# GRU, hyperbolic, attention and MLP message passing on a dense graph

A Trainium2 kernel in raw Bass, and a series of changes to it. Each change is traced through the code, then its result is given.

The kernel runs eight passes over a 4096-node graph, each in eight blocks of 512 destination nodes: a GRU pass, a hyperbolic pass, an attention pass and five MLP rounds. The sync engine streams every block's adjacency in eight chunks through `ring`, and the tensor engine accumulates each block into one of two `acc` banks, issuing the small matmuls of the block before as slots between the chunks. The scalar engine copies sums out of PSUM and evaluates activations, the vector engine does the elementwise work, norms and the softmax apart from its Exp and sums, and both share the temporaries `t`. The engines are ordered only by counting semaphores such as `agg_copied`, `mm_done`, `dve_part`, `nodes_ready` and `out_ready`, whose wait values are computed from pass and block. Inside the vector engine, `Steps` waits on `dve_steps` after dependent instructions.

## The inputs

The reference program's inputs, by name, type and shape:

~~~text
x: float32 [4096, 128]
adj: float32 [4096, 4096]
L0_gnn_W_msg: float32 [128, 128]
L0_gnn_b_msg: float32 [128]
L0_gnn_W_ih: float32 [384, 128]
L0_gnn_W_hh: float32 [384, 128]
L0_gnn_b_ih: float32 [384]
L0_gnn_b_hh: float32 [384]
L1_gnn_embed: float32 [128, 128]
L1_gnn_layer: float32 [256, 128]
L1_gnn_embed_bias: float32 [128]
L1_gnn_layer_bias: float32 [128]
L2_gnn_H_v: float32 [128, 1]
L3_gnn_v_node_feats: float32 [4096, 128]
L3_gnn_uv_W1: float32 [128, 128]
L3_gnn_uv_b1: float32 [128]
L3_gnn_uv_W2: float32 [128, 128]
L3_gnn_uv_b2: float32 [128]
L3_gnn_uv_W3: float32 [128, 128]
L3_gnn_uv_b3: float32 [128]
L3_gnn_vu_W1: float32 [128, 128]
L3_gnn_vu_b1: float32 [128]
L3_gnn_vu_W2: float32 [128, 128]
L3_gnn_vu_b2: float32 [128]
L3_gnn_vu_W3: float32 [128, 128]
L3_gnn_vu_b3: float32 [128]
~~~

## The kernel

This version passes the check below.

~~~python
import concourse.bass as bass
from concourse import mybir
from contextlib import ExitStack
FP32 = mybir.dt.float32
ALU = mybir.AluOpType
ACT = mybir.ActivationFunctionType
AX = mybir.AxisListType
N, F = 4096, 128
P = 128
TILES = N // P
BW = 512
BLOCKS = N // BW
QT = BW // P
CHUNKS = TILES // QT
NEG = -1e9
EPS = 1e-7
MAX_TANH = 1.0 - 1e-6
LN_EPS = 1e-5
SLOPE = 0.01
GRU, HYPER, ATTN, MLP0, ROUNDS = 0, 1, 2, 3, 5
PASSES = MLP0 + ROUNDS
SMALL = {GRU: 6, HYPER: 6, ATTN: 1}
(W_MSG, W_IH, W_HH, W_EMBED, W_TOP, W_BOT, W_UV, W_VU, W_ALL) = (0, 1, 4, 7, 8, 9, 10, 13, 16)
(C_MSG, C_IH, C_HH, C_UV, C_VU, C_ALL) = (0, 1, 4, 7, 9, 11)
R_EMBED, R_LAYER, R_HV, R_UV, R_VU, R_ALL = range(6)
class Steps:
    def __init__(self, engine, sem):
        self.engine, self.sem, self.n = engine, sem, 0
    def then(self, instruction):
        self.n += 1
        instruction.then_inc(self.sem, 1)
        self.engine.wait_ge(self.sem, self.n)
    def restart(self):
        self.engine.sem_clear(self.sem)
        self.n = 0
def small_before(layer, b):
    at = {GRU: 0, HYPER: SMALL[GRU] * BLOCKS, ATTN: (SMALL[GRU] + SMALL[HYPER]) * BLOCKS,
          PASSES - 1: (SMALL[GRU] + SMALL[HYPER] + SMALL[ATTN]) * BLOCKS}[layer]
    return b * SMALL.get(layer, 1) + at
def build(nc, adj, x_nodes, x_feats, weights, columns, rows, out):
    with ExitStack() as ctx:
        def sb(name, *shape):
            return ctx.enter_context(nc.sbuf_tensor(name, [P, *shape], FP32))
        def sem(name):
            return ctx.enter_context(nc.semaphore(name))
        ring = sb("ring", CHUNKS, QT, BW)
        nodes = [sb(f"nodes{i}", TILES, F) for i in range(4)]
        x_in, x_gru, lifted, top_part = nodes
        x_hyper, x_attn = x_gru, lifted
        rounds = [x_attn, x_in, x_gru, x_in, x_gru]
        written = [x_in, x_gru, x_in, x_gru, None]
        xT = sb("xT", N)
        w = sb("w", W_ALL, P)
        cols = sb("cols", C_ALL)
        bias_rz = sb("bias_rz", 2)
        brow = sb("brow", R_ALL, F)
        ident = sb("ident", P)
        ones = sb("ones", P)
        score = sb("score", TILES)
        x_sq = sb("x_sq", TILES)
        bias_sq = sb("bias_sq", 2)
        aggT = sb("aggT", BW)
        sqT = sb("sqT", BW)
        t = [sb(f"t{i}", BW) for i in range(6)]
        big = sb("big", QT, BW)
        valid = sb("valid", 2, BW)
        mx = sb("mx", QT, BW)
        stats = sb("stats", QT, 6)
        mv = sb("mv", QT, 2)
        s_in = sb("s_in", 2 * QT)
        s_out = sb("s_out", 2 * QT)
        sc = sb("sc", 24, QT)
        acc = ctx.enter_context(nc.psum_tensor("acc", [P, 2, BW], FP32))
        epi = ctx.enter_context(nc.psum_tensor("epi", [P, 6, BW], FP32))
        e = [epi[:, i, :] for i in range(6)]
        adj_loaded = [sem(f"adj_loaded{c}") for c in range(CHUNKS)]
        adj_used = sem("adj_used")
        params_loaded = sem("params_loaded")
        feats_loaded = sem("feats_loaded")
        consts_ready = sem("consts_ready")
        bias_ready = sem("bias_ready")
        agg_copied = sem("agg_copied")
        mm_done = sem("mm_done")
        act_part = sem("act_part")
        dve_part = sem("dve_part")
        gate_lin = sem("gate_lin")
        gate_new = sem("gate_new")
        gate_rz = sem("gate_rz")
        ln_out = sem("ln_out")
        w_copied = sem("w_copied")
        top_copied = sem("top_copied")
        small_asked, small_done = sem("small_asked"), sem("small_done")
        nodes_ready = sem("nodes_ready")
        hidden_lin = sem("hidden_lin")
        max_ready, max_turned = sem("max_ready"), sem("max_turned")
        maxcol_ready, maxrow_ready = sem("maxcol_ready"), sem("maxrow_ready")
        shifted = sem("shifted")
        probs_ready = sem("probs_ready")
        out_ready, out_stored = sem("out_ready"), sem("out_stored")
        dve_steps, pool_steps = sem("dve_steps"), sem("pool_steps")
        SLOTS = {GRU: 5, HYPER: 1, ATTN: 1}
        def mm_before(p, b):
            per = [SLOTS.get(k, 3) for k in range(PASSES)]
            return b * per[p] + sum(per[:p]) * BLOCKS
        block = ctx.enter_context(nc.Block())
        @block.sync
        def _(sp):
            sp.dma_start(w[:, :, :], weights).then_inc(params_loaded, 16)
            sp.dma_start(cols[:, :], columns).then_inc(params_loaded, 16)
            sp.dma_start(brow[:, :, :].rearrange("p r f -> p (r f)"),
                         rows.to_broadcast([P, R_ALL * F])).then_inc(params_loaded, 16)
            def load(g, b, c, first=False):
                if not first:
                    sp.wait_ge(adj_used, (g - 1) * CHUNKS + c + 1)
                sp.dma_start(ring[:, c, :, :], adj[b, c]).then_inc(adj_loaded[c], 16)
            sp.dma_start(x_in[:, 0:QT, :], x_nodes[:, 0:QT, :]).then_inc(feats_loaded, 16)
            for c in range(CHUNKS):
                load(0, 0, c, first=True)
                if c == 0:
                    sp.dma_start(x_in[:, QT:, :], x_nodes[:, QT:, :]).then_inc(feats_loaded, 16)
            sp.dma_start(xT[:, :], x_feats).then_inc(feats_loaded, 16)
            for p in range(PASSES):
                with sp.Fori(0 if p else 1, BLOCKS) as b:
                    for c in range(CHUNKS):
                        load(b + p * BLOCKS, b, c)
            sp.wait_ge(out_stored, 16 * BLOCKS)
        @block.gpsimd
        def _(pool):
            steps = Steps(pool, pool_steps)
            steps.then(nc.gpsimd.memset(ident[:, :], 0.0))
            nc.gpsimd.affine_select(out=ident[:, :], in_=ident[:, :], compare_op=ALU.not_equal,
                                    fill=1.0, base=0, pattern=[[-1, P]],
                                    channel_multiplier=1).then_inc(consts_ready, 1)
            nc.gpsimd.memset(ones[:, :], 1.0).then_inc(consts_ready, 1)
            def store(b):
                pool.wait_ge(out_ready, b + 1)
                nc.gpsimd.dma_start(out[:, bass.ds(b * QT, QT), :],
                                    top_part[:, bass.ds(b * QT, QT), :]).then_inc(out_stored, 16)
            with pool.Fori(0, BLOCKS) as b:
                store(b)
        @block.tensor
        def _(pe):
            def mm(o, lhsT, rhs, start=True, stop=True):
                return nc.tensor.matmul(o, lhsT, rhs, start=start, stop=stop)
            def weight(k):
                return w[:, k, :]
            def gru_msg(b):
                pe.wait_ge(agg_copied, b + 1)
                mm(e[0][:, :], weight(W_MSG), aggT[:, :]).then_inc(mm_done, 1)
            def gru_gates(b):
                pe.wait_ge(act_part, b * 2 + 1)
                feats = xT[:, bass.ds(b * BW, BW)]
                for g in range(2):
                    mm(e[1 + g][:, :], weight(W_IH + g), t[0][:, :], stop=False)
                    mm(e[1 + g][:, :], weight(W_HH + g), feats, start=False)
                mm(e[3][:, :], weight(W_IH + 2), t[0][:, :])
                mm(e[4][:, :], weight(W_HH + 2), feats).then_inc(mm_done, 1)
            def to_nodes(dst, src, done):
                for q in range(QT):
                    last = nc.tensor.transpose(dst[:, q * P:(q + 1) * P],
                                               src[:, q * P:(q + 1) * P], ident[:, :])
                last.then_inc(done, 1)
            def gru_turn(b):
                pe.wait_ge(dve_part, b + 1)
                to_nodes(e[5], t[3], mm_done)
            def gru_turn_back(b):
                pe.wait_ge(ln_out, b + 1)
                to_nodes(e[0], t[4], mm_done)
            def gru_embed(b):
                pe.wait_ge(act_part, b * 2 + 2)
                for k, o in ((W_EMBED, e[1]), (W_TOP, e[2])):
                    for q in range(QT):
                        s = slice(q * P, (q + 1) * P)
                        last = mm(o[:, s], t[5][:, s], weight(k))
                last.then_inc(mm_done, 1)
            def hyper_out(b):
                pe.wait_ge(agg_copied, b + (BLOCKS + 1))
                for q in range(QT):
                    s = slice(q * P, (q + 1) * P)
                    mm(e[0][:, s], aggT[:, s], weight(W_BOT))
                for q in range(QT):
                    last = mm(e[1][:, q:q + 1], sqT[:, q * P:(q + 1) * P], ones[:, 0:1])
                last.then_inc(mm_done, 1)
            def attn_turn(b):
                pe.wait_ge(agg_copied, b + (ATTN * BLOCKS + 1))
                to_nodes(e[4], t[0], mm_done)
            def mlp_slots(r):
                k = (W_UV, W_VU)[r % 2]
                n = r * BLOCKS
                def first(b):
                    pe.wait_ge(agg_copied, b + (MLP0 * BLOCKS + n + 1))
                    mm(e[0][:, :], weight(k), aggT[:, :]).then_inc(mm_done, 1)
                def second(b):
                    pe.wait_ge(dve_part, 2 * b + (BLOCKS + 2 * n + 1))
                    mm(e[1][:, :], weight(k + 1), t[0][:, :]).then_inc(mm_done, 1)
                def third(b):
                    pe.wait_ge(dve_part, 2 * b + (BLOCKS + 2 * n + 2))
                    for q in range(QT):
                        s = slice(q * P, (q + 1) * P)
                        last = mm(e[2][:, s], t[1][:, s], weight(k + 2))
                    last.then_inc(mm_done, 1)
                return {0: first, 2: second, 4: third}
            slots = [{0: gru_msg, 1: gru_gates, 3: gru_turn, 5: gru_turn_back, 6: gru_embed},
                     {0: hyper_out}, {1: attn_turn}]
            slots += [mlp_slots(r) for r in range(ROUNDS)]
            def run_slot(p, b, c):
                if c in slots[p]:
                    slots[p][c](b)
            def aggregate(p, value, b, bank, before, first=False):
                g = b + p * BLOCKS
                for c in range(CHUNKS):
                    if p and first:
                        pe.wait_ge(nodes_ready, (p - 1) * BLOCKS + c + 1)
                    pe.wait_ge(adj_loaded[c], g * 16 + 16)
                    for q in range(QT):
                        j = c * QT + q
                        last = mm(acc[:, bank, :], value[:, j, :], ring[:, c, q, :],
                                  start=j == 0, stop=j == TILES - 1)
                    last.then_inc(adj_used, 1)
                    if before:
                        run_slot(*before, c)
            def attend(b, bank, before):
                pe.wait_ge(max_ready, b + 1)
                to_nodes(e[2], mx[:, 0, :], max_turned)
                pe.wait_ge(maxcol_ready, b + 1)
                to_nodes(e[3], t[1], maxrow_ready)
                for c in range(CHUNKS):
                    pe.wait_ge(probs_ready, b * CHUNKS + (c + 1))
                    for q in range(QT):
                        j = c * QT + q
                        flags = dict(start=j == 0, stop=j == TILES - 1)
                        mm(acc[:, bank, :], x_hyper[:, j, :], ring[:, c, q, :], **flags)
                        last = mm(e[bank][:, :], ones[:, :], ring[:, c, q, :], **flags)
                    last.then_inc(adj_used, 1)
                    if before:
                        run_slot(*before, c)
            pe.wait_ge(params_loaded, 48)
            pe.wait_ge(consts_ready, 2)
            pe.wait_ge(feats_loaded, 48)
            for p in range(PASSES):
                value = [x_in, lifted, x_hyper, *rounds][p]
                def one(b, bank, before, first=False):
                    if p == ATTN:
                        attend(b, bank, before)
                    else:
                        aggregate(p, value, b, bank, before, first)
                if p == ATTN:
                    for c in range(CHUNKS):
                        run_slot(HYPER, BLOCKS - 1, c)
                    one(0, 0, None)
                else:
                    one(0, 0, (p - 1, BLOCKS - 1) if p else None, first=True)
                with pe.Fori(0, (BLOCKS - 2) // 2) as i:
                    for k in (1, 2):
                        one(i * 2 + k, k % 2, (p, i * 2 + (k - 1)))
                one(BLOCKS - 1, (BLOCKS - 1) % 2, (p, BLOCKS - 2))
            for c in range(CHUNKS):
                run_slot(PASSES - 1, BLOCKS - 1, c)
        @block.scalar
        def _(act):
            def aggregated(p, b):
                act.wait_ge(adj_used, (b + p * BLOCKS) * CHUNKS + CHUNKS)
            def temps_free(p, b):
                if 0 < p < PASSES - 1:
                    act.wait_ge(nodes_ready, b + p * BLOCKS)
                elif not isinstance(b, int):
                    act.wait_ge(nodes_ready if p == 0 else out_ready, b)
            def small(layer, b, k, func):
                act.wait_ge(small_asked, small_before(layer, b) + k)
                nc.scalar.activation(s_out[:, :], s_in[:, :], func).then_inc(small_done, 1)
            def gru(b):
                aggregated(GRU, b)
                nc.scalar.activation(aggT[:, :], acc[:, b % 2, :], ACT.Copy).then_inc(agg_copied, 1)
                temps_free(GRU, b)
                act.wait_ge(mm_done, mm_before(GRU, b) + 1)
                nc.scalar.activation(t[0][:, :], e[0][:, :], ACT.Relu,
                                     bias=cols[:, C_MSG:C_MSG + 1]).then_inc(act_part, 1)
                act.wait_ge(mm_done, mm_before(GRU, b) + 2)
                for g in range(2):
                    last = nc.scalar.activation(t[1 + g][:, :], e[1 + g][:, :], ACT.Sigmoid,
                                                bias=bias_rz[:, g:g + 1])
                last.then_inc(gate_rz, 1)
                act.wait_ge(gate_lin, b + 1)
                nc.scalar.activation(t[3][:, :], t[1][:, :], ACT.Tanh,
                                     bias=cols[:, C_IH + 2:C_IH + 3]).then_inc(gate_new, 1)
                small(GRU, b, 1, ACT.Sqrt)
                act.wait_ge(ln_out, b + 1)
                nc.scalar.activation(x_gru[:, bass.ds(b * QT, QT), :].rearrange("p q f -> p (q f)"),
                                     t[4][:, :], ACT.Copy)
                act.wait_ge(mm_done, mm_before(GRU, b) + 4)
                nc.scalar.activation(t[5][:, :], e[0][:, :], ACT.Copy).then_inc(act_part, 1)
                act.wait_ge(mm_done, mm_before(GRU, b) + 5)
                nc.scalar.activation(t[0][:, :], e[1][:, :], ACT.Copy).then_inc(w_copied, 1)
                nc.scalar.activation(top_part[:, bass.ds(b * QT, QT), :].rearrange("p q f -> p (q f)"),
                                     e[2][:, :], ACT.Copy).then_inc(top_copied, 1)
                for k, func in enumerate((ACT.Sqrt, ACT.Ln, ACT.Tanh, ACT.Sqrt, ACT.Ln)):
                    small(GRU, b, k + 2, func)
            def hyper(b):
                aggregated(HYPER, b)
                nc.scalar.activation(aggT[:, :], acc[:, b % 2, :], ACT.Copy)
                nc.scalar.activation(sqT[:, :], acc[:, b % 2, :], ACT.Square).then_inc(agg_copied, 1)
                for k, func in enumerate((ACT.Sqrt, ACT.Tanh, ACT.Sqrt, ACT.Ln, ACT.Tanh, ACT.Sqrt)):
                    small(HYPER, b, k + 1, func)
            def attn(b, before=None):
                for c in range(CHUNKS):
                    act.wait_ge(shifted, b * CHUNKS + (c + 1))
                    nc.scalar.activation(ring[:, c, :, :], ring[:, c, :, :],
                                         ACT.Exp).then_inc(probs_ready, 1)
                    if c == 4 and before is not None:
                        small(ATTN, before, 1, ACT.Sqrt)
            def mlp(r, b):
                p = MLP0 + r
                aggregated(p, b)
                nc.scalar.activation(aggT[:, :], acc[:, b % 2, :], ACT.Copy).then_inc(agg_copied, 1)
                temps_free(p, b)
                for k in range(2):
                    act.wait_ge(mm_done, mm_before(p, b) + (k + 1))
                    c = (C_UV, C_VU)[r % 2] + k
                    nc.scalar.activation(t[2 + k][:, :], e[k][:, :], ACT.Identity,
                                         bias=cols[:, c:c + 1]).then_inc(hidden_lin, 1)
                if p == PASSES - 1:
                    small(p, b, 1, ACT.Sqrt)
            act.wait_ge(params_loaded, 48)
            act.wait_ge(bias_ready, 1)
            gru(0)
            with act.Fori(1, BLOCKS) as b:
                gru(b)
            with act.Fori(0, BLOCKS) as b:
                hyper(b)
            attn(0)
            with act.Fori(1, BLOCKS) as b:
                attn(b, b - 1)
            small(ATTN, BLOCKS - 1, 1, ACT.Sqrt)
            for r in range(ROUNDS - 1):
                with act.Fori(0, BLOCKS) as b:
                    mlp(r, b)
            mlp(ROUNDS - 1, 0)
            with act.Fori(1, BLOCKS) as b:
                mlp(ROUNDS - 1, b)
        @block.vector
        def _(dve):
            v = nc.vector
            steps = Steps(dve, dve_steps)
            then = steps.then
            row = [sc[:, k, :] for k in range(24)]
            A, B, C, R, Q = row[:5]
            HALF = slice(0, QT)
            REST = slice(QT, 2 * QT)
            def at(buffer, b):
                return buffer[:, bass.ds(b * QT, QT), :]
            def tiles(x):
                return x[:, :].rearrange("p (q f) -> p q f", q=QT)
            def per_row(x):
                return x.unsqueeze(2).to_broadcast([P, QT, F])
            def per_feature(k):
                return brow[:, k, :].unsqueeze(1).to_broadcast([P, QT, F])
            def tt(o, a, b, op):
                return v.tensor_tensor(o, a, b, op)
            def ts(o, a, s1, s2, op0, op1=None):
                return v.tensor_scalar(o, a, s1, s2, op0, *([op1] if op1 is not None else []))
            def stt(o, a, s, b, op0, op1):
                return v.scalar_tensor_tensor(o, a, s, b, op0, op1)
            def ask(layer, b, k, instruction):
                instruction.then_inc(small_asked, 1)
                dve.wait_ge(small_done, small_before(layer, b) + k)
            def layernorm(y, o, layer, b, k, done):
                for q in range(QT):
                    last = v.bn_stats(stats[:, q, :], y[:, q, :])
                then(last)
                for q in range(QT):
                    last = v.bn_aggr(mv[:, q, :], stats[:, q, :])
                then(last)
                ask(layer, b, k, ts(s_in[:, HALF], mv[:, :, 1], LN_EPS, None, ALU.add))
                then(v.reciprocal(row[5], s_out[:, HALF]))
                for q in range(QT):
                    last = ts(o[:, q, :], y[:, q, :], mv[:, q, 0:1], row[5][:, q:q + 1],
                              ALU.subtract, ALU.mult)
                done(last)
            def atanh_over(n, o, layer, b, k):
                c, u, lg, small, sq, near = row[6:12]
                then(ts(c, n, MAX_TANH, None, ALU.min))
                ts(u, c, -1.0, 1.0, ALU.mult, ALU.add)
                then(tt(sq, c, c, ALU.mult))
                then(v.reciprocal(u, u))
                ask(layer, b, k, stt(s_in[:, HALF], c, 1.0, u, ALU.add, ALU.mult))
                then(ts(small, sq, 1 / 9, 1 / 7, ALU.mult, ALU.add))
                for term in (1 / 5, 1 / 3, 1.0):
                    then(tt(small, small, sq, ALU.mult))
                    then(ts(small, small, term, None, ALU.add))
                then(tt(small, small, c, ALU.mult))
                then(ts(lg, s_out[:, HALF], 0.5, None, ALU.mult))
                then(tt(small, small, lg, ALU.subtract))
                then(ts(near, c, 0.125, None, ALU.is_lt))
                then(tt(small, small, near, ALU.mult))
                then(tt(lg, lg, small, ALU.add))
                then(v.reciprocal(u, n))
                then(tt(o, lg, u, ALU.mult))
            def mobius(y, root, bias, layer, b, k):
                nu, th, x2, xy, den = row[12:17]
                then(tt(nu, C, root, ALU.mult))
                then(ts(nu, nu, EPS, None, ALU.max))
                ask(layer, b, k, v.tensor_copy(s_in[:, HALF], nu))
                then(v.reciprocal(nu, nu))
                then(tt(th, s_out[:, HALF], C, ALU.mult))
                then(tt(th, th, nu, ALU.mult))
                then(tt(x2, th, th, ALU.mult))
                then(tt(x2, x2, Q, ALU.mult))
                then(stt(xy, th, 2.0, R, ALU.mult, ALU.mult))
                then(ts(xy, xy, 1.0, None, ALU.add))
                then(stt(den, x2, bias_sq[:, bias:bias + 1], xy, ALU.mult, ALU.add))
                then(ts(den, den, EPS, None, ALU.max))
                then(v.reciprocal(den, den))
                then(ts(xy, xy, bias_sq[:, bias:bias + 1], None, ALU.add))
                then(tt(xy, xy, th, ALU.mult))
                then(tt(A, xy, den, ALU.mult))
                then(ts(x2, x2, -1.0, 1.0, ALU.mult, ALU.add))
                then(tt(B, x2, den, ALU.mult))
            def moved(y, o, scratch, bias):
                tt(tiles(o), tiles(y), per_row(A), ALU.mult)
                then(tt(tiles(scratch), per_feature(bias), per_row(B), ALU.mult))
                then(tt(o[:, :], o[:, :], scratch[:, :], ALU.add))
            def gru(b):
                feats = xT[:, bass.ds(b * BW, BW)]
                dve.wait_ge(gate_rz, b + 1)
                then(stt(t[1][:, :], e[4][:, :], cols[:, C_HH + 2:C_HH + 3], t[1][:, :],
                         ALU.add, ALU.mult))
                tt(t[1][:, :], t[1][:, :], e[3][:, :], ALU.add).then_inc(gate_lin, 1)
                dve.wait_ge(gate_new, b + 1)
                then(tt(t[1][:, :], feats, t[3][:, :], ALU.subtract))
                then(tt(t[1][:, :], t[1][:, :], t[2][:, :], ALU.mult))
                then(tt(t[1][:, :], t[1][:, :], t[3][:, :], ALU.add))
                tt(t[3][:, :], feats, t[1][:, :], ALU.add).then_inc(dve_part, 1)
                dve.wait_ge(mm_done, mm_before(GRU, b) + 3)
                layernorm(tiles(e[5]), tiles(t[4]), GRU, b, 1, lambda i: i.then_inc(ln_out, 1))
                dve.wait_ge(w_copied, b + 1)
                dve.wait_ge(ln_out, b + 1)
                tt(t[5][:, :], t[4][:, :], t[4][:, :], ALU.mult)
                tt(t[2][:, :], t[0][:, :], t[0][:, :], ALU.mult)
                then(tt(tiles(t[3]), tiles(t[0]), per_feature(R_EMBED), ALU.mult))
                v.tensor_reduce(s_in[:, HALF], tiles(t[5]), AX.X, ALU.add)
                v.tensor_reduce(R, tiles(t[3]), AX.X, ALU.add)
                then(v.tensor_reduce(Q, tiles(t[2]), AX.X, ALU.add))
                v.tensor_copy(x_sq[:, bass.ds(b * QT, QT)], s_in[:, HALF])
                ask(GRU, b, 2, v.tensor_copy(s_in[:, REST], Q))
                norm, root = row[17], row[18]
                ts(norm, s_out[:, HALF], EPS, None, ALU.max)
                then(v.tensor_copy(root, s_out[:, REST]))
                atanh_over(norm, C, GRU, b, 3)
                mobius(t[0], root, 0, GRU, b, 4)
                moved(t[0], t[1], t[2], R_EMBED)
                then(tt(t[2][:, :], t[1][:, :], t[1][:, :], ALU.mult))
                v.tensor_reduce(s_in[:, HALF], tiles(t[2]), AX.X, ALU.add).then_inc(small_asked, 1)
                dve.wait_ge(small_done, small_before(GRU, b) + 5)
                then(ts(norm, s_out[:, HALF], EPS, None, ALU.max))
                atanh_over(norm, C, GRU, b, 6)
                tt(at(lifted, b), tiles(t[1]), per_row(C), ALU.mult).then_inc(nodes_ready, 1)
            def hyper(b):
                dve.wait_ge(mm_done, mm_before(HYPER, b) + 1)
                qa, na, beta, root = row[17], row[18], row[19], row[20]
                v.tensor_copy(qa, e[1][:, 0:QT])
                ask(HYPER, b, 1, v.tensor_copy(s_in[:, HALF], e[1][:, 0:QT]))
                then(ts(na, s_out[:, HALF], EPS, None, ALU.max))
                ask(HYPER, b, 2, v.tensor_copy(s_in[:, HALF], na))
                then(v.reciprocal(na, na))
                then(tt(beta, s_out[:, HALF], na, ALU.mult))
                tt(tiles(t[0]), tiles(e[0]), per_row(beta), ALU.mult)
                then(tt(qa, qa, beta, ALU.mult))
                dve.wait_ge(top_copied, b + 1)
                tt(tiles(t[0]), tiles(t[0]), at(top_part, b), ALU.add)
                then(tt(qa, qa, beta, ALU.mult))
                tt(s_in[:, HALF], qa, x_sq[:, bass.ds(b * QT, QT)], ALU.add)
                tt(t[1][:, :], t[0][:, :], t[0][:, :], ALU.mult)
                then(tt(tiles(t[2]), tiles(t[0]), per_feature(R_LAYER), ALU.mult))
                v.tensor_reduce(R, tiles(t[2]), AX.X, ALU.add)
                then(v.tensor_reduce(Q, tiles(t[1]), AX.X, ALU.add))
                ask(HYPER, b, 3, v.tensor_copy(s_in[:, REST], Q))
                ts(na, s_out[:, HALF], EPS, None, ALU.max)
                then(v.tensor_copy(root, s_out[:, REST]))
                atanh_over(na, C, HYPER, b, 4)
                mobius(t[0], root, 1, HYPER, b, 5)
                moved(t[0], t[1], t[2], R_LAYER)
                then(tt(tiles(t[1]), tiles(t[1]), at(x_gru, b), ALU.add))
                layernorm(tiles(t[1]), tiles(t[2]), HYPER, b, 6, then)
                v.tensor_copy(at(x_hyper, b), tiles(t[2]))
                then(tt(tiles(t[3]), tiles(t[2]), per_feature(R_HV), ALU.mult))
                v.tensor_reduce(score[:, bass.ds(b * QT, QT)], tiles(t[3]), AX.X,
                                ALU.add).then_inc(nodes_ready, 1)
            def logits(b, c):
                dve.wait_ge(adj_loaded[c], b * 16 + (ATTN * BLOCKS + 1) * 16)
                chunk = ring[:, c, :, :]
                then(ts(big[:, :, :], chunk, 0.0, NEG, ALU.is_equal, ALU.mult))
                for q in range(QT):
                    j = c * QT + q
                    last = stt(ring[:, c, q, :], ring[:, c, q, :], score[:, j:j + 1], big[:, q, :],
                               ALU.mult, ALU.add)
                then(last)
                if c == 0:
                    then(v.tensor_copy(mx[:, :, :], chunk))
                else:
                    then(tt(mx[:, :, :], mx[:, :, :], chunk, ALU.max))
            def maxima(b):
                then(tt(mx[:, 0:2, :], mx[:, 0:2, :], mx[:, 2:4, :], ALU.max))
                tt(mx[:, 0, :], mx[:, 0, :], mx[:, 1, :], ALU.max).then_inc(max_ready, 1)
                dve.wait_ge(max_turned, b + 1)
                then(v.tensor_reduce(row[0], tiles(e[2]), AX.X, ALU.max))
                v.tensor_copy(tiles(t[1]), per_row(row[0])).then_inc(maxcol_ready, 1)
                dve.wait_ge(maxrow_ready, b + 1)
                then(ts(valid[:, b % 2, :], e[3][:, :], NEG, None, ALU.is_gt))
            def shift(b, c):
                tt(ring[:, c, :, :], ring[:, c, :, :],
                   e[3][:, :].unsqueeze(1).to_broadcast([P, QT, BW]),
                   ALU.subtract).then_inc(shifted, 1)
            def attended(b):
                dve.wait_ge(adj_used, b * CHUNKS + (ATTN * BLOCKS + 1) * CHUNKS)
                then(v.reciprocal(t[2][:, :], epi[:, b % 2, :]))
                then(tt(t[2][:, :], t[2][:, :], valid[:, b % 2, :], ALU.mult))
                tt(t[0][:, :], acc[:, b % 2, :], t[2][:, :], ALU.mult).then_inc(agg_copied, 1)
            def attn_norm(b):
                dve.wait_ge(mm_done, mm_before(ATTN, b) + 1)
                then(tt(tiles(t[3]), tiles(e[4]), at(x_hyper, b), ALU.add))
                layernorm(tiles(t[3]), at(x_attn, b), ATTN, b, 1,
                          lambda i: i.then_inc(nodes_ready, 1))
            def attn(b, before=None, after=None):
                for c in range(CHUNKS):
                    shift(b, c)
                    if before is not None:
                        if c == 1:
                            attended(before)
                        if c == 4:
                            attn_norm(before)
                    if after is not None and c >= 3:
                        logits(after, c - 3)
                if after is not None:
                    for c in range(CHUNKS - 3, CHUNKS):
                        logits(after, c)
                    maxima(after)
            def leaky(o, x):
                return stt(o, x, SLOPE, x, ALU.mult, ALU.max)
            def mlp(r, b):
                p = MLP0 + r
                for k in range(2):
                    dve.wait_ge(hidden_lin, 2 * b + (2 * r * BLOCKS + k + 1))
                    leaky(t[k][:, :], t[2 + k][:, :]).then_inc(dve_part, 1)
                dve.wait_ge(mm_done, mm_before(p, b) + 3)
                then(tt(tiles(t[4]), tiles(e[2]), per_feature((R_UV, R_VU)[r % 2]), ALU.add))
                if p < PASSES - 1:
                    leaky(at(written[r], b), tiles(t[4])).then_inc(nodes_ready, 1)
                else:
                    then(leaky(t[5][:, :], t[4][:, :]))
                    then(tt(tiles(t[5]), tiles(t[5]), at(x_attn, b), ALU.add))
                    layernorm(tiles(t[5]), at(top_part, b), p, b, 1,
                              lambda i: i.then_inc(out_ready, 1))
            dve.wait_ge(params_loaded, 48)
            v.tensor_tensor(bias_rz[:, :], cols[:, C_IH:C_IH + 2], cols[:, C_HH:C_HH + 2], ALU.add)
            v.memset(s_in[:, :], 1.0)
            for k, r in enumerate((R_EMBED, R_LAYER)):
                then(tt(t[k][:, 0:F], brow[:, r, :], brow[:, r, :], ALU.mult))
                last = v.tensor_reduce(bias_sq[:, k:k + 1], t[k][:, 0:F], AX.X, ALU.add)
            last.then_inc(bias_ready, 1)
            dve.wait_ge(bias_ready, 1)
            dve.wait_ge(feats_loaded, 48)
            with dve.Fori(0, BLOCKS) as b:
                steps.restart()
                gru(b)
            with dve.Fori(0, BLOCKS) as b:
                steps.restart()
                hyper(b)
            dve.wait_ge(nodes_ready, (HYPER + 1) * BLOCKS)
            steps.restart()
            for c in range(CHUNKS):
                logits(0, c)
            maxima(0)
            attn(0, after=1)
            with dve.Fori(1, BLOCKS - 1) as b:
                steps.restart()
                attn(b, b - 1, b + 1)
            steps.restart()
            attn(BLOCKS - 1, BLOCKS - 2)
            attended(BLOCKS - 1)
            attn_norm(BLOCKS - 1)
            for r in range(ROUNDS):
                with dve.Fori(0, BLOCKS) as b:
                    steps.restart()
                    mlp(r, b)
def kernel(x, adj, L0_gnn_W_msg, L0_gnn_b_msg, L0_gnn_W_ih, L0_gnn_W_hh, L0_gnn_b_ih, L0_gnn_b_hh,
           L1_gnn_embed, L1_gnn_layer, L1_gnn_embed_bias, L1_gnn_layer_bias, L2_gnn_H_v,
           L3_gnn_v_node_feats, L3_gnn_uv_W1, L3_gnn_uv_b1, L3_gnn_uv_W2, L3_gnn_uv_b2,
           L3_gnn_uv_W3, L3_gnn_uv_b3, L3_gnn_vu_W1, L3_gnn_vu_b1, L3_gnn_vu_W2, L3_gnn_vu_b2,
           L3_gnn_vu_W3, L3_gnn_vu_b3):
    import numpy as np
    import concourse.bacc as bacc
    from concourse.bass_utils import run_bass_kernel_spmd
    def a(v):
        return np.asarray(v)
    adj_blocks = a(adj).reshape(BLOCKS, BW, CHUNKS, QT, P).transpose(0, 2, 4, 3, 1)
    xs = a(x)
    weights = np.concatenate(
        [a(L0_gnn_W_msg).T, a(L0_gnn_W_ih).T, a(L0_gnn_W_hh).T, a(L1_gnn_embed),
         a(L1_gnn_layer)[:F], a(L1_gnn_layer)[F:], a(L3_gnn_uv_W1), a(L3_gnn_uv_W2),
         a(L3_gnn_uv_W3), a(L3_gnn_vu_W1), a(L3_gnn_vu_W2), a(L3_gnn_vu_W3)], axis=1)
    columns = np.stack(
        [a(L0_gnn_b_msg), *a(L0_gnn_b_ih).reshape(3, F), *a(L0_gnn_b_hh).reshape(3, F),
         a(L3_gnn_uv_b1), a(L3_gnn_uv_b2), a(L3_gnn_vu_b1), a(L3_gnn_vu_b2)], axis=1)
    rows = np.concatenate([a(L1_gnn_embed_bias), a(L1_gnn_layer_bias), a(L2_gnn_H_v)[:, 0],
                           a(L3_gnn_uv_b3), a(L3_gnn_vu_b3)])[None, :]
    arrays = {
        "adj": adj_blocks, "x_nodes": xs.reshape(TILES, P, F).transpose(1, 0, 2),
        "x_feats": xs.T, "weights": weights.reshape(F, W_ALL, P), "columns": columns, "rows": rows,
    }
    arrays = {f"in_{k}": np.ascontiguousarray(v) for k, v in arrays.items()}
    nc = bacc.Bacc("TRN2", target_bir_lowering=False, num_devices=1)
    args = [nc.dram_tensor(k, v.shape, FP32, kind="ExternalInput").ap() for k, v in arrays.items()]
    args.append(nc.dram_tensor("out", (P, TILES, F), FP32, kind="ExternalOutput").ap())
    build(nc, *args)
    r = run_bass_kernel_spmd(nc, [arrays], core_ids=[0])
    return np.ascontiguousarray(np.asarray(r.results[0]["out"]).transpose(1, 0, 2)).reshape(N, F)
~~~

## The check

Each version is built for the chip and then run in the instruction-level simulator with its race detector on. The run must end, and the outputs must be finite and agree with the reference within bounds. A version can fail by a data race (a PSUM bank conflict among them), a semaphore race, a deadlock, NaN or inf, wrong values, a read of memory that it has not written, or a refusal by the build. The simulator fills memory that was never written with NaN and refuses most reads of bytes that still belong to an earlier tile.

## Change 1, to the kernel above

~~~diff
--- before.py
+++ after.py
@@ -206,8 +206,12 @@
             def run_slot(p, b, c):
                 if c in slots[p]:
                     slots[p][c](b)
+            def before_block(g, b):
+                if not (isinstance(b, int) and g < 2):
+                    pe.wait_ge(agg_copied, g - 1)
             def aggregate(p, value, b, bank, before, first=False):
                 g = b + p * BLOCKS
+                before_block(g, b)
                 for c in range(CHUNKS):
                     if p and first:
                         pe.wait_ge(nodes_ready, (p - 1) * BLOCKS + c + 1)
@@ -224,6 +228,7 @@
                 to_nodes(e[2], mx[:, 0, :], max_turned)
                 pe.wait_ge(maxcol_ready, b + 1)
                 to_nodes(e[3], t[1], maxrow_ready)
+                before_block(b + ATTN * BLOCKS, b)
                 for c in range(CHUNKS):
                     pe.wait_ge(probs_ready, b * CHUNKS + (c + 1))
                     for q in range(QT):
@@ -261,10 +266,10 @@
             def aggregated(p, b):
                 act.wait_ge(adj_used, (b + p * BLOCKS) * CHUNKS + CHUNKS)
             def temps_free(p, b):
-                if 0 < p < PASSES - 1:
+                if p < PASSES - 1:
                     act.wait_ge(nodes_ready, b + p * BLOCKS)
-                elif not isinstance(b, int):
-                    act.wait_ge(nodes_ready if p == 0 else out_ready, b)
+                else:
+                    act.wait_ge(out_ready, b)
             def small(layer, b, k, func):
                 act.wait_ge(small_asked, small_before(layer, b) + k)
                 nc.scalar.activation(s_out[:, :], s_in[:, :], func).then_inc(small_done, 1)
@@ -322,8 +327,7 @@
                     small(p, b, 1, ACT.Sqrt)
             act.wait_ge(params_loaded, 48)
             act.wait_ge(bias_ready, 1)
-            gru(0)
-            with act.Fori(1, BLOCKS) as b:
+            with act.Fori(0, BLOCKS) as b:
                 gru(b)
             with act.Fori(0, BLOCKS) as b:
                 hyper(b)
~~~

The change adds `before_block`, a wait on `agg_copied` ahead of a block's matmuls in `aggregate` and `attend`, rewrites `temps_free` without its integer test, and folds `gru(0)` into the loop. Two things are to be checked: whether `agg_copied` can always reach `g - 1` without work that PE issues only after that wait, and whether `temps_free` names a semaphore and count that protect `t` in every pass.

`agg_copied` rises once per block in every pass: by the scalar engine in `gru`, `hyper` and `mlp`, and by `attended` in the attention pass. The reader of block `g - 2` therefore brings it to `g - 1`. The slot of block `g - 2` (`gru_msg`, `hyper_out`, `attn_turn` or `first`) waits for that same count, and PE issues it before block `g` starts. The one integer block with `g < 2`, block 0 of the first pass, is skipped, and the loop's first wait, at `g` 1, asks for 0. Every other new wait repeats one already met.

In `gru` the vector engine's last read of `t` is `tt(at(lifted, b), tiles(t[1]), per_row(C), ALU.mult).then_inc(nodes_ready, 1)`. Block 0 asks for 0 and block `b` for `b`, so that read precedes the next Sigmoid into `t[1]`. Passes 3 to 6 ask for `b + p * BLOCKS`, which seven passes of eight increments supply.

The last pass asks `out_ready` for `b`. At its block 0, `aggregated` needs chunk 7, which PE takes only after `nodes_ready` 56, so the round before has finished with `t`. Every count is reachable and sufficient.

Verdict: it passes the check.

Result: the version passed the check.

## Change 2, on top of change 1

~~~diff
--- before.py
+++ after.py
@@ -266,10 +266,10 @@
             def aggregated(p, b):
                 act.wait_ge(adj_used, (b + p * BLOCKS) * CHUNKS + CHUNKS)
             def temps_free(p, b):
-                if p < PASSES - 1:
+                if 0 < p < PASSES - 1:
                     act.wait_ge(nodes_ready, b + p * BLOCKS)
-                else:
-                    act.wait_ge(out_ready, b)
+                elif not isinstance(b, int):
+                    act.wait_ge(nodes_ready if p == 0 else out_ready, b)
             def small(layer, b, k, func):
                 act.wait_ge(small_asked, small_before(layer, b) + k)
                 nc.scalar.activation(s_out[:, :], s_in[:, :], func).then_inc(small_done, 1)
@@ -335,12 +335,9 @@
             with act.Fori(1, BLOCKS) as b:
                 attn(b, b - 1)
             small(ATTN, BLOCKS - 1, 1, ACT.Sqrt)
-            for r in range(ROUNDS - 1):
+            for r in range(ROUNDS):
                 with act.Fori(0, BLOCKS) as b:
                     mlp(r, b)
-            mlp(ROUNDS - 1, 0)
-            with act.Fori(1, BLOCKS) as b:
-                mlp(ROUNDS - 1, b)
         @block.vector
         def _(dve):
             v = nc.vector
~~~

The change restores the earlier `temps_free`, with its integer test, and runs the last round's `mlp` in one loop from block 0, as `gru` already is. Two things are to be checked: whether the waits that `temps_free` emits for the loop variable can be met at block 0 of `gru` and of the last `mlp` round, and whether `out_ready` at `b` covers the last round's reuse of `t[2]` and `t[3]`.

Both loops start at 0 with a loop variable, so `isinstance(b, int)` is false and a wait is emitted at block 0. In `gru` it asks `nodes_ready` for 0, and in the last round it asks `out_ready` for 0. At a later block `b`, `nodes_ready` needs `gru(b - 1)` on the vector engine, whose sixth `small` the scalar engine issued before leaving that block. `out_ready` needs the Sqrt issued at the end of the preceding `mlp` and `third(b - 1)`, which PE runs at chunk 4 of block `b` without help from the waiting engine. All these counts can be met.

`t[2]` and `t[3]` are read by `leaky(t[k][:, :], t[2 + k][:, :]).then_inc(dve_part, 1)`. The vector engine then waits for `mm_done` from `third`, which itself waited for both of those increments, and only afterwards reaches the `layernorm` that raises `out_ready`. Count `b` therefore includes both reads of block `b - 1`.

At block 0, `aggregated` waits for all eight chunks of that block of pass 7, and PE took the last after `nodes_ready` 56. Round 3 has then finished, so the first writes are ordered too.

Verdict: it passes the check.

Result: the version passed the check.

## Change 3, on top of change 2

~~~diff
--- before.py
+++ after.py
@@ -266,10 +266,7 @@
             def aggregated(p, b):
                 act.wait_ge(adj_used, (b + p * BLOCKS) * CHUNKS + CHUNKS)
             def temps_free(p, b):
-                if 0 < p < PASSES - 1:
-                    act.wait_ge(nodes_ready, b + p * BLOCKS)
-                elif not isinstance(b, int):
-                    act.wait_ge(nodes_ready if p == 0 else out_ready, b)
+                act.wait_ge(nodes_ready, b + p * BLOCKS)
             def small(layer, b, k, func):
                 act.wait_ge(small_asked, small_before(layer, b) + k)
                 nc.scalar.activation(s_out[:, :], s_in[:, :], func).then_inc(small_done, 1)
~~~

The change reduces `temps_free` to a single wait on `nodes_ready` at `b + p * BLOCKS` for every pass that calls it. Two things are to be checked: whether `nodes_ready` receives enough increments to meet that count for every block of the last pass, and whether at pass `GRU` the count is met at block 0 and protects `t[0]`, `t[1]` and `t[2]` at later blocks.

`nodes_ready` rises once per block in `gru`, `hyper` and `attn_norm`, and in `mlp` only under `if p < PASSES - 1:`. Seven passes of eight blocks give 56; the last round raises `out_ready` instead. In pass 7 the wait is for `b + 56`: block 0 asks for 56 and gets it, block 1 asks for 57, which no instruction supplies.

The scalar engine stops there, after raising `agg_copied` for block 1 but before its first `hidden_lin`. That semaphore stands at 64 + 2 = 66, and the vector engine's `mlp` waits for 67. `dve_part` then stays at 8 + 64 + 2 = 74, while `second(1)`, issued by PE at chunk 2 of block 2, waits for 75. `out_ready` stays at 1, and `store` wants 2. Every other engine's wait leads back to the scalar engine.

In pass `GRU`, block 0 asks for 0 and block `b` for `b`. The `lifted` product raises the count as it reads `t[1]`; `t[0]` and `t[2]` are read before it in the same block. That place holds, but the last round halts at its second block.

Verdict: it deadlocks.

Result: the version deadlocked.

~~~text
DeadlockException: Deadlock detected!
simulate(): machine quiescent with 41 timeline(s) still parked — deadlock:
  core 0 I-2790: parked on DeviceAcquire { device: Engine { engine: PE, component: WAIT_STAGE }, role: OTHER, parts: DeviceParts { mask: 65535, mode: 0 } }
  core 0 I-2790: parked on SemWait { wait: SyncWait { sync_type: semaphore, id: 116, ant_name: Some("dve_part"), wait_mode: sem_ge_reg, wait_value: None, wait_reg: Some("PE_tmp_2787") }, receive_overhead_ns: 29 }
  core 0 I-2792: parked on DeviceAcquire { device: Engine { engine: PE, component: WAIT_STAGE }, role: OTHER, parts: DeviceParts { mask: 65535, mode: 0 } }
  core 0 I-2793: parked on DeviceAcquire { device: Engine { engine: PE, component: WAIT_STAGE }, role: OTHER, parts: DeviceParts { mask: 65535, mode: 0 } }
[cut]
~~~

## Change 4, to the kernel above

~~~diff
--- before.py
+++ after.py
@@ -331,12 +331,9 @@
             with act.Fori(1, BLOCKS) as b:
                 attn(b, b - 1)
             small(ATTN, BLOCKS - 1, 1, ACT.Sqrt)
-            for r in range(ROUNDS - 1):
+            for r in range(ROUNDS):
                 with act.Fori(0, BLOCKS) as b:
                     mlp(r, b)
-            mlp(ROUNDS - 1, 0)
-            with act.Fori(1, BLOCKS) as b:
-                mlp(ROUNDS - 1, b)
         @block.vector
         def _(dve):
             v = nc.vector
~~~

The change runs all blocks of the last `mlp` round on the scalar engine in one loop, in place of a separate call for block 0. Two things are to be checked: whether the `out_ready` wait in `temps_free` can be met at block 0, and whether `t[2]` and `t[3]` from the preceding round have been read before block 0 of the last round overwrites them.

Inside `with act.Fori(0, BLOCKS) as b:` the block is a loop variable, so for `p` 7 `temps_free` emits `act.wait_ge(out_ready, b)`. At block 0 it asks for 0, which the semaphore holds from the start. At block `b` it asks for one increment from each of the `b` earlier blocks. Block `b - 1` needs the Sqrt that the scalar engine issues at the end of that `mlp`, and `third(b - 1)`, which PE runs at chunk 4 of block `b`. Neither lies behind the wait, so it is met.

In round 3 block 7 the two `leaky` calls read `t[2]` and `t[3]` and bring `dve_part` to 8 + 64 = 72. `third(7)` of that round waits for `2 * b + (BLOCKS + 2 * n + 2)`, which is 14 + 8 + 48 + 2 = 72, and PE issues it at chunk 4 of block 0 in pass 7.

The scalar engine's `aggregated` for that block asks `adj_used` for 56 * 8 + 8 = 456, which includes chunks 5 to 7, issued behind that wait. Its write of `t[2]` comes later still, so both old values have been read.

Verdict: it passes the check.

Result: the version passed the check.

## Change 5, to the kernel above

~~~diff
--- before.py
+++ after.py
@@ -206,8 +206,12 @@
             def run_slot(p, b, c):
                 if c in slots[p]:
                     slots[p][c](b)
+            def before_block(g, b):
+                if not (isinstance(b, int) and g < 2):
+                    pe.wait_ge(agg_copied, g - 1)
             def aggregate(p, value, b, bank, before, first=False):
                 g = b + p * BLOCKS
+                before_block(g, b)
                 for c in range(CHUNKS):
                     if p and first:
                         pe.wait_ge(nodes_ready, (p - 1) * BLOCKS + c + 1)
~~~

The change adds `before_block`, which makes the tensor engine wait for `agg_copied` at `g - 1` before the matmuls of a block in `aggregate`, but not in `attend`. Two things are to be checked: whether `agg_copied` can reach `g - 1` from work already issued when each wait is met, and whether `attend`, without such a wait, writes an `acc` bank only after its earlier contents are read.

Every block in every pass raises `agg_copied` once, so the reader of block `g - 2` brings it to `g - 1`. PE meets that count in the slot of block `g - 2`: `gru_msg`, `hyper_out`, `attn_turn` and `first` each wait for their global block number plus one, and that slot is issued before block `g` begins. Blocks 0 and 1 of the first pass ask for nothing or for 0. Block 24, the first after attention, asks for 23, which `attn_turn(6)` required during `attend(7)`. No wait depends on work still to be issued.

In `attend`, block 0 overwrites bank 0 and block 1 bank 1, which held hyper blocks 6 and 7. `hyper_out(7)` runs ahead of `one(0, 0, None)` and waits for 7 + 9 = 16, so both have been copied.

From block 2 on, `attend(b)` reuses the bank of block `b - 2`. `attn_turn(b - 2)` ran at chunk 1 of `attend(b - 1)` and waited for `b + 15`. That increment sits on the vector instruction reading `acc[:, b % 2, :]`, so each bank is read before it is rewritten.

Verdict: it passes the check.

Result: the version passed the check.

## Change 6, on top of change 1

~~~diff
--- before.py
+++ after.py
@@ -327,7 +327,8 @@
                     small(p, b, 1, ACT.Sqrt)
             act.wait_ge(params_loaded, 48)
             act.wait_ge(bias_ready, 1)
-            with act.Fori(0, BLOCKS) as b:
+            gru(0)
+            with act.Fori(1, BLOCKS) as b:
                 gru(b)
             with act.Fori(0, BLOCKS) as b:
                 hyper(b)
@@ -335,12 +336,9 @@
             with act.Fori(1, BLOCKS) as b:
                 attn(b, b - 1)
             small(ATTN, BLOCKS - 1, 1, ACT.Sqrt)
-            for r in range(ROUNDS - 1):
+            for r in range(ROUNDS):
                 with act.Fori(0, BLOCKS) as b:
                     mlp(r, b)
-            mlp(ROUNDS - 1, 0)
-            with act.Fori(1, BLOCKS) as b:
-                mlp(ROUNDS - 1, b)
         @block.vector
         def _(dve):
             v = nc.vector
~~~

The change takes block 0 of `gru` back out of its scalar-engine loop and puts block 0 of the last `mlp` round into its loop. Two things are to be checked: whether `temps_free` emits a wait that `gru(0)` can meet with an integer block, and whether the last round's loop waits on `out_ready` with counts that are reachable and protect `t[2]` and `t[3]`.

In the version it starts from, `temps_free` has no integer test: for `p < PASSES - 1` it waits on `nodes_ready` at `b + p * BLOCKS`. With `b` 0 and `p` 0 that is 0, which holds from the start. The loop from block 1 then asks for `b`, one increment from each earlier `gru` block on the vector engine, placed on the product that reads `t[1]` last. The separate call and the loop together cover blocks 0 to 7 once each.

The last round has `p` 7 and waits on `out_ready` at `b`. Block 0 asks for 0. A later block needs the `layernorm` of block `b - 1`, whose Sqrt the scalar engine issued at the end of that block and whose input PE makes at chunk 4 of block `b`, so the count is reachable. That `layernorm` comes after both `leaky` reads of `t[2]` and `t[3]`.

For block 0 the reads to protect are those of round 3. `aggregated` waits for the eight chunks of pass 7's block 0, and PE takes chunk 7 after `nodes_ready` 56, the end of round 3. Both buffers are protected.

Verdict: it passes the check.

Result: the version passed the check.

## Change 7, on top of change 2

~~~diff
--- before.py
+++ after.py
@@ -18,6 +18,7 @@
 LN_EPS = 1e-5
 SLOPE = 0.01
 GRU, HYPER, ATTN, MLP0, ROUNDS = 0, 1, 2, 3, 5
+GRU_STEPS, HYPER_STEPS, ATTN_STEPS, MLP_STEPS, LAST_STEPS = 67, 51, 33, 1, 6
 PASSES = MLP0 + ROUNDS
 SMALL = {GRU: 6, HYPER: 6, ATTN: 1}
 (W_MSG, W_IH, W_HH, W_EMBED, W_TOP, W_BOT, W_UV, W_VU, W_ALL) = (0, 1, 4, 7, 8, 9, 10, 13, 16)
@@ -25,14 +26,18 @@
 R_EMBED, R_LAYER, R_HV, R_UV, R_VU, R_ALL = range(6)
 class Steps:
     def __init__(self, engine, sem):
-        self.engine, self.sem, self.n = engine, sem, 0
+        self.engine, self.sem, self.base, self.n = engine, sem, 0, 0
     def then(self, instruction):
         self.n += 1
         instruction.then_inc(self.sem, 1)
-        self.engine.wait_ge(self.sem, self.n)
-    def restart(self):
-        self.engine.sem_clear(self.sem)
-        self.n = 0
+        self.engine.wait_ge(self.sem, self.base + self.n)
+    def loop(self, first, end, steps, body):
+        start = self.base + self.n
+        with self.engine.Fori(first, end) as b:
+            self.base, self.n = (b - first) * steps + start, 0
+            body(b)
+            assert self.n == steps, self.n
+        self.base, self.n = start + (end - first) * steps, 0
 def small_before(layer, b):
     at = {GRU: 0, HYPER: SMALL[GRU] * BLOCKS, ATTN: (SMALL[GRU] + SMALL[HYPER]) * BLOCKS,
           PASSES - 1: (SMALL[GRU] + SMALL[HYPER] + SMALL[ATTN]) * BLOCKS}[layer]
@@ -182,7 +187,7 @@
                     last = mm(e[1][:, q:q + 1], sqT[:, q * P:(q + 1) * P], ones[:, 0:1])
                 last.then_inc(mm_done, 1)
             def attn_turn(b):
-                pe.wait_ge(agg_copied, b + (ATTN * BLOCKS + 1))
+                pe.wait_ge(dve_part, b + (BLOCKS + 1))
                 to_nodes(e[4], t[0], mm_done)
             def mlp_slots(r):
                 k = (W_UV, W_VU)[r % 2]
@@ -191,10 +196,10 @@
                     pe.wait_ge(agg_copied, b + (MLP0 * BLOCKS + n + 1))
                     mm(e[0][:, :], weight(k), aggT[:, :]).then_inc(mm_done, 1)
                 def second(b):
-                    pe.wait_ge(dve_part, 2 * b + (BLOCKS + 2 * n + 1))
+                    pe.wait_ge(dve_part, 2 * b + (2 * BLOCKS + 2 * n + 1))
                     mm(e[1][:, :], weight(k + 1), t[0][:, :]).then_inc(mm_done, 1)
                 def third(b):
-                    pe.wait_ge(dve_part, 2 * b + (BLOCKS + 2 * n + 2))
+                    pe.wait_ge(dve_part, 2 * b + (2 * BLOCKS + 2 * n + 2))
                     for q in range(QT):
                         s = slice(q * P, (q + 1) * P)
                         last = mm(e[2][:, s], t[1][:, s], weight(k + 2))
@@ -265,18 +270,12 @@
         def _(act):
             def aggregated(p, b):
                 act.wait_ge(adj_used, (b + p * BLOCKS) * CHUNKS + CHUNKS)
-            def temps_free(p, b):
-                if 0 < p < PASSES - 1:
-                    act.wait_ge(nodes_ready, b + p * BLOCKS)
-                elif not isinstance(b, int):
-                    act.wait_ge(nodes_ready if p == 0 else out_ready, b)
             def small(layer, b, k, func):
                 act.wait_ge(small_asked, small_before(layer, b) + k)
                 nc.scalar.activation(s_out[:, :], s_in[:, :], func).then_inc(small_done, 1)
             def gru(b):
                 aggregated(GRU, b)
                 nc.scalar.activation(aggT[:, :], acc[:, b % 2, :], ACT.Copy).then_inc(agg_copied, 1)
-                temps_free(GRU, b)
                 act.wait_ge(mm_done, mm_before(GRU, b) + 1)
                 nc.scalar.activation(t[0][:, :], e[0][:, :], ACT.Relu,
                                      bias=cols[:, C_MSG:C_MSG + 1]).then_inc(act_part, 1)
@@ -317,7 +316,6 @@
                 p = MLP0 + r
                 aggregated(p, b)
                 nc.scalar.activation(aggT[:, :], acc[:, b % 2, :], ACT.Copy).then_inc(agg_copied, 1)
-                temps_free(p, b)
                 for k in range(2):
                     act.wait_ge(mm_done, mm_before(p, b) + (k + 1))
                     c = (C_UV, C_VU)[r % 2] + k
@@ -560,29 +558,20 @@
             last.then_inc(bias_ready, 1)
             dve.wait_ge(bias_ready, 1)
             dve.wait_ge(feats_loaded, 48)
-            with dve.Fori(0, BLOCKS) as b:
-                steps.restart()
-                gru(b)
-            with dve.Fori(0, BLOCKS) as b:
-                steps.restart()
-                hyper(b)
+            steps.loop(0, BLOCKS, GRU_STEPS, gru)
+            steps.loop(0, BLOCKS, HYPER_STEPS, hyper)
             dve.wait_ge(nodes_ready, (HYPER + 1) * BLOCKS)
-            steps.restart()
             for c in range(CHUNKS):
                 logits(0, c)
             maxima(0)
             attn(0, after=1)
-            with dve.Fori(1, BLOCKS - 1) as b:
-                steps.restart()
-                attn(b, b - 1, b + 1)
-            steps.restart()
+            steps.loop(1, BLOCKS - 1, ATTN_STEPS, lambda b: attn(b, b - 1, b + 1))
             attn(BLOCKS - 1, BLOCKS - 2)
             attended(BLOCKS - 1)
             attn_norm(BLOCKS - 1)
             for r in range(ROUNDS):
-                with dve.Fori(0, BLOCKS) as b:
-                    steps.restart()
-                    mlp(r, b)
+                steps.loop(0, BLOCKS, MLP_STEPS if r < ROUNDS - 1 else LAST_STEPS,
+                           lambda b: mlp(r, b))
 def kernel(x, adj, L0_gnn_W_msg, L0_gnn_b_msg, L0_gnn_W_ih, L0_gnn_W_hh, L0_gnn_b_ih, L0_gnn_b_hh,
            L1_gnn_embed, L1_gnn_layer, L1_gnn_embed_bias, L1_gnn_layer_bias, L2_gnn_H_v,
            L3_gnn_v_node_feats, L3_gnn_uv_W1, L3_gnn_uv_b1, L3_gnn_uv_W2, L3_gnn_uv_b2,
~~~

The change replaces the clearing of `dve_steps` with running counts, makes `attn_turn` wait on `dve_part`, raises the `dve_part` counts in `mlp_slots`, and removes `temps_free`. Two things are to be checked: whether `dve_part` receives the increments that `attn_turn`, `second` and `third` wait for, and whether the remaining waits keep `gru` from overwriting `t[1]` and `t[2]` before the previous block's last read.

`dve_part` rises once per `gru` block, to 8, and after that only in the `leaky` calls of `mlp`. `attended` still ends in `.then_inc(agg_copied, 1)`. `attn_turn(0)` now waits for 9 during `attend(1)`, and PE cannot reach the MLP passes that would raise it; `second` and `third` start at 17 and 18, against 9 and 10 supplied. That is a deadlock in pass 2, but pass 0 comes first.

In `gru` the scalar engine writes `t[1]` and `t[2]` by Sigmoid after `mm_done` reaches `5b + 2`. Its last wait on the vector engine in block `b - 1` is the sixth `small_asked`. The last read of `t[2]` carries the fifth, so it is ordered. `t[1]` is read by `tt(at(lifted, b), tiles(t[1]), per_row(C), ALU.mult)`, issued after the sixth request and the rest of `atanh_over`.

PE adds no order: `gru_msg`, `gru_gates` and `before_block` wait on counts raised by the scalar engine, `aggregate` has no `nodes_ready` wait in pass 0, and the turns of block `b - 1` precede the sixth request. In block 1 the Sigmoid can overwrite `t[1]` while block 0's product still reads it.

Verdict: it fails with a data race.

Result: the version failed with a data race.

~~~text
RaceCondition: Single-core race (core 0)
WRITE(t1) without proper synchronization with prior op READ(t1) which is DVE instruction #101, but this WRITE is only synchronized with DVE instructions through #85.
Prior Instruction I-3613 : DVE TensorTensor out=[dt.float32@nodes2_set:R[DVE_tmp_3618][[4096, 128], [1, 512]]] in=[dt.float32@t1_set:[[512, 128], [1, 512]], dt.float32@sc_set+8:[[96, 128], [1, 4], [0, 128]]] op=AluOpType.mult  update:S[nodes_ready]++1
Current Instruction I-2918 : ACT Activation wait:S[mm_done]>=R[Activation_tmp_2915] out=[dt.float32@t1_set:[[512, 128], [1, 512]]] in=[dt.float32@epi_set+512:[[3072, 128], [1, 512]], dt.float32@bias_rz_set:[[2, 128], [1, 1]], 1, 0] func=ActivationFunctionType.Sigmoid 
~~~
